# A change to a kernel

A Trainium2 kernel in raw Bass. Each change is traced through the code before it is run; then its result is given, and at the end why.

## The inputs

From the reference program:

~~~python
kernel_name = 'mk_seq_postln_d1_jaxref_r4_c45933'
_drawn_inputs = setup_inputs
def setup_inputs(seed: int=0):
    np.random.seed(seed)
    _w = jnp.asarray
    def _L0_attn_setup():
        import jax, jax.numpy as jnp
        import numpy as np
        K_FACTOR = 0.5
        key = jax.random.key(seed)
        k1, k2, k3, k4 = jax.random.split(key, 4)
        B, S, H, I = (1, 512, 1024, 2752)
        x = jax.random.normal(k1, (B, S, H), dtype=jnp.float32)
        w_gate = jax.random.normal(k2, (I, H), dtype=jnp.float32) * 0.02
        w_up = jax.random.normal(k3, (I, H), dtype=jnp.float32) * 0.02
        w_down = jax.random.normal(k4, (H, I), dtype=jnp.float32) * 0.02
        return {'x': x, 'w_gate': w_gate, 'w_up': w_up, 'w_down': w_down}
    _L0_attn_in = _L0_attn_setup()
    def _L0_ffn_setup():
        import jax, jax.numpy as jnp
        import numpy as np
        LORA_SCALING = 1.0 / 2.0
        def _qlora_linear(x, wq, A, B):
            w = jnp.tile(wq, (1, 4))
            base = x @ w.T
            lora = x @ A.T @ B.T
            return base + lora * LORA_SCALING
        key = jax.random.key(seed)
        ks = jax.random.split(key, 10)
        d, h, r = (1024, 2752, 2)
        return {'x': jax.random.normal(ks[0], (16, 1, d), dtype=jnp.float32), 'w1q': jax.random.normal(ks[1], (h, d // 4), dtype=jnp.float32) * 0.02, 'a1': jax.random.normal(ks[2], (r, d), dtype=jnp.float32) * 0.02, 'b1': jax.random.normal(ks[3], (h, r), dtype=jnp.float32) * 0.02, 'w3q': jax.random.normal(ks[4], (h, d // 4), dtype=jnp.float32) * 0.02, 'a3': jax.random.normal(ks[5], (r, d), dtype=jnp.float32) * 0.02, 'b3': jax.random.normal(ks[6], (h, r), dtype=jnp.float32) * 0.02, 'w2q': jax.random.normal(ks[7], (d, h // 4), dtype=jnp.float32) * 0.02, 'a2': jax.random.normal(ks[8], (r, h), dtype=jnp.float32) * 0.02, 'b2': jax.random.normal(ks[9], (d, r), dtype=jnp.float32) * 0.02}
    _L0_ffn_in = _L0_ffn_setup()
    _d = {'L0_attn_x': _L0_attn_in['x'], 'L0_attn_w_gate': _L0_attn_in['w_gate'], 'L0_attn_w_up': _L0_attn_in['w_up'], 'L0_attn_w_down': _L0_attn_in['w_down'], 'L0_ffn_w1q': _L0_ffn_in['w1q'], 'L0_ffn_a1': _L0_ffn_in['a1'], 'L0_ffn_b1': _L0_ffn_in['b1'], 'L0_ffn_w3q': _L0_ffn_in['w3q'], 'L0_ffn_a3': _L0_ffn_in['a3'], 'L0_ffn_b3': _L0_ffn_in['b3'], 'L0_ffn_w2q': _L0_ffn_in['w2q'], 'L0_ffn_a2': _L0_ffn_in['a2'], 'L0_ffn_b2': _L0_ffn_in['b2']}
    _x0 = _d['L0_attn_x']
    _d['L0_attn_x'] = jax.random.normal(jax.random.fold_in(jax.random.key(seed), 1), (2, 1024, 1024), dtype=_x0.dtype)
    del _x0
    return _d
def setup_inputs(seed=0):
    import zlib
    import numpy as np
    out = dict(_drawn_inputs(seed))
    spreads = {}
    factors = {'L0_ffn_a1': 8.0,
     'L0_ffn_b1': 8.0,
     'L0_ffn_a3': 8.0,
     'L0_ffn_b3': 8.0,
     'L0_ffn_a2': 8.0,
     'L0_ffn_b2': 8.0}
    for name, (base, spread) in spreads.items():
        noise = np.random.default_rng([zlib.crc32(name.encode()), seed]).standard_normal(out[name].shape)
        drawn = base * np.exp(spread * noise) if base else spread * noise
        out[name] = jnp.asarray(drawn.astype(out[name].dtype))
    for name, factor in factors.items():
        out[name] = (out[name] * factor).astype(out[name].dtype)
    return out
~~~

## The kernel

This version passes the check below. Parts that the changes do not touch are left out, as marked.

~~~python
from contextlib import ExitStack
import concourse.bass as bass
from concourse import mybir
F32 = mybir.dt.float32
F32R = mybir.dt.float32r
I8 = mybir.dt.int8
I32 = mybir.dt.int32
ALU = mybir.AluOpType
ACT = mybir.ActivationFunctionType
AX = mybir.AxisListType
P = 128
TOK, H, I = 2048, 1024, 2752
TB = 512
NB = TOK // TB
# ... lines 15 to 36 stand in the diff
IQ = I // Q4
CQ = -(-IQ // P)
LASTQ = IQ - (CQ - 1) * P
HALF = P // 2
PAIR = HALF + LASTQ
R = 2
# ... lines 43 to 45 left out
LR = 96
NW2 = 2 * CQ
UP = 32
QUAD = (0, UP, 2 * UP, 3 * UP)
# ... lines 50 to 75 stand in the diff
    return Q4 if c < CQ - 1 else Q4 // 2
def number(h, p, bb):
    return 2 * PAIRS * h + 2 * p + bb
def ends(p):
    return p % 2 == 1 or p == PAIRS - 1
# ... lines 81 to 83 left out
class Steps:
    def __init__(self, eng, sem):
        self.eng, self.sem, self.base, self.n, self.outer = eng, sem, 0, 0, []
    def mark(self, ins):
        ins.then_inc(self.sem, 1)
        self.n += 1
        return self
    def done(self):
        self.eng.wait_ge(self.sem, self.base + self.n)
    def done_apart(self, passed):
        self.done()
        self.eng.sem_inc(passed, 1)
    def loop(self, i, per):
        self.outer.append((self.base, self.n))
        self.base, self.n = self.base + self.n + i * per, 0
    def end(self, per, count):
        assert self.n == per, (self.n, per)
        base, n = self.outer.pop()
        self.base, self.n = base, n + per * count
def program(nc, xT, xtok, wg, wu, wd, w13, w2, a13, a2, b1, b3, b2, out):
    x1 = nc.dram_tensor("x1", (NB, P, NT, H), F32, kind="Internal").ap()
    with ExitStack() as ctx:
# ... lines 106 to 112 left out
        at = {"next": start}
# ... lines 114 to 124 left out
        hTh = sb("hTh", [P, NC, TB], F32R, 4)
        hTl = sb("hTl", [P, NC, TB], F32R, 4)
        s0 = sb("s0", [P, NT * I], F32, 4, offset=at["hTh"])
        w0 = sb("w0", [P, NT * I], F32, 4, offset=at["hTl"])
        xTh = sb("xTh", [P, KH, TB], F32R, 4)
        xTl = sb("xTl", [P, KH, TB], F32R, 4)
        wh = sb("wh", [P, RING * CW], F32R, 4)
        wl = sb("wl", [P, RING * CW], F32R, 4)
        x_in_place = sb("x_in_place", [P, KH, TB], F32, 4, offset=at["xTl"])
        w_in_place = sb("w_in_place", [P, RING * CW], F32, 4, offset=at["wl"])
# ... lines 135 to 137 left out
        ident = sb("ident", [P, P], F32, 4)
# ... lines 139 to 232 left out
        banks = [bank(f"bank{i}") for i in range(8)]
        raw_in = [sem(f"raw_in{i}") for i in range(RING)]
        w13_in = [[sem(f"w13_in{i}{w}") for w in range(2)] for i in range(2)]
        x_raw = [sem(f"x_raw{i}") for i in range(KH)]
        x_hi, x_lo = sem("x_hi"), sem("x_lo")
        w2_raw = [sem(f"w2_raw{i}") for i in range(NW2)]
        w2_hi, w2_lo = sem("w2_hi"), sem("w2_lo")
        hi_done, lo_done, pe_used = sem("hi_done"), sem("lo_done"), sem("pe_used")
# ... lines 241 to 243 left out
        t_done, t_hi, t_lo = sem("t_done"), sem("t_hi"), sem("t_lo")
# ... lines 245 to 261 left out
        passed_dve, passed_pool, passed_pe, passed_sp = (
            sem("passed_dve"), sem("passed_pool"), sem("passed_pe"), sem("passed_sp"))
        exact_s = sem("exact_s")
        consts, dve_s, act_s, pool_s = sem("consts"), sem("dve_s"), sem("act_s"), sem("pool_s")
        block = ctx.enter_context(nc.Block())
        FRONT, BACK = slice(0, NT - 1), slice(NT - 1, NT)
# ... lines 268 to 303 stand in the diff
                sp.dma_start(y[:, :, :], xtok[b, :, :, :]).then_inc(x_in, 16)
            load_gate(0)
# ... lines 306 to 312 stand in the diff
                load_up(b)
            def load_w2():
                sp.wait_ge(pe_used, LAST_D)
                for d in range(NW2):
                    rows = rows_of(d // 2)
                    sp.dma_start(w2_in_place[0:rows, d // 2, (d % 2) * 512:(d % 2 + 1) * 512],
                                 w2[d // 2, 0:rows, (d % 2) * 512:(d % 2 + 1) * 512]).then_inc(w2_raw[d], 16)
            def load_small():
                sp.wait_ge(t_done, NC * NB)
                sp.dma_start(a13s[:, :, :], a13).then_inc(small_in, 16)
                sp.dma_start(a2raw[:, :, :], a2).then_inc(small_in, 16)
            def load_b():
                sp.wait_ge(b_zero, 2)
                for g in range(3):
                    for i, src in enumerate((b1, b3, b1, b3)):
                        r0 = UP * i + R * g
                        sp.dma_start(braw[r0:r0 + R, :], src).then_inc(b_in, 16)
                    for i in range(2):
                        r0 = 32 * g + R * i
                        sp.dma_start(b2raw[r0:r0 + R, :], b2).then_inc(b_in, 16)
            def load_xa(b, t):
                sp.wait_ge(x1_out, 16 * NT * (b + 1))
                i = NT * b + t
                if i >= 2:
                    sp.sem_inc(passed_sp, 1)
                    sp.wait_ge(x1t_done, i - 1)
                sp.sem_inc(passed_sp, 1)
                sp.dma_start(xa[:, i % 2, :], x1[b, :, t, :]).then_inc(xa_in[i % 2], 16)
            def load_13(h, p):
                n = PAIRS * h + p
                if n >= 2:
                    sp.wait_ge(w13_used, n - 1)
                else:
                    sp.wait_ge(pe_used, LAST_D + 2 * Y_ROWS)
                if h and p < 2:
                    sp.sem_inc(passed_sp, 1)
                    sp.wait_ge(out_done, 16 * NT * (2 * h - 1))
                for w in range(2):
                    sp.sem_inc(passed_sp, 1)
                    sp.dma_start(w13_in_place[:, n % 2, w, :], w13[p, w, :, :]).then_inc(w13_in[n % 2][w], 16)
            def load_y(b):
                if b % 2 == 0:
                    sp.wait_ge(w13_used, PAIRS * (b // 2 + 1))
                    sp.sem_inc(passed_sp, 1)
                    for i in range(2):
                        sp.dma_start(ya[i][:, :, :], x1[b, :, 2 * i:2 * i + 2, :]).then_inc(y_in[0], 16)
                else:
                    if b == 1:
                        sp.wait_ge(x1_out, 16 * NT * NB)
                    else:
# ... lines 363 to 369 stand in the diff
                    load_small()
                if d == 7:
                    load_xa(0, 0)
# ... lines 373 to 396 left out
            sp.wait_ge(out_done, 16 * NT * NB)
        @block.gpsimd
        def _(pool):
            nc.gpsimd.memset(ident[:], 0.0).then_inc(pool_s, 1)
            pool.wait_ge(pool_s, 1)
            nc.gpsimd.affine_select(out=ident[:], in_=ident[:], compare_op=ALU.not_equal, fill=1.0, base=0,
                                    pattern=[[-1, P]], channel_multiplier=1).then_inc(consts, 1)
            nc.gpsimd.iota(iota8[:], pattern=[[1, 8]], base=0, channel_multiplier=0,
# ... lines 405 to 407 left out
            def less(hi, lo, landed, done):
                nc.gpsimd.tensor_tensor(lo, landed, hi.bitcast(F32), ALU.subtract).then_inc(done, 1)
            def low(n, hi, lo, landed):
# ... lines 411 to 431 stand in the diff
                    if b == 1 and KH <= i < KH + NT:
                        gate_times_up(NJ - 1, i - KH)
            def inv_std(n, whole=slice(0, NT)):
# ... lines 435 to 456 stand in the diff
                    filled = 2
                    def fill(part, value):
                        nonlocal filled
# ... lines 460 to 469 left out
                                fill(part[p0:p0 + n, i:i + 1], old[i])
                    pool.sem_inc(split_ready, 1)
                    fill(sel[:, :, :].bitcast(F32), 0.0)
# ... lines 473 to 480 stand in the diff
            def low_13(h, p):
                n = PAIRS * h + p
# ... lines 483 to 490 left out
            def pairs(h):
                for p in range(PAIRS):
                    if p < PAIRS - 1:
# ... lines 494 to 511 left out
        def _(act):
            st = Steps(act, act_s)
# ... lines 514 to 525 stand in the diff
            def evac(b, j):
                for t in range(NT):
# ... lines 528 to 548 stand in the diff
                for r in range(ROUNDS):
                    act.wait_ge(probe, ROUNDS * b + r + 1)
                    for t in (2, 3):
                        for h in range(2):
                            st.done()
                            ins = nc.scalar.activation(junka[:, :], v[:, t, h * (I // 2):(h + 1) * (I // 2)], ACT.Sign,
                                                       bias=negt[:, t:t + 1], accum_out=ssum[:, t - 2, h:h + 1])
                            st.mark(ins)
# ... lines 557 to 559 left out
                    act.sem_inc(signs, 1)
                    for _ in range(behind):
                        piece()
            def turned(b, j, p):
                for m, c in enumerate(SETS[j]):
# ... lines 565 to 575 stand in the diff
                    if j == 1:
                        norm(b - 1)
# ... lines 578 to 586 left out
            def send_tile(n, t, whole, dst, sent):
                act.wait_ge(norm_done, NT * n + t + 1)
                act.dma_start(dst, whole).then_inc(sent, 16)
# ... lines 590 to 595 left out
            def copy_u(j):
                for t in range(NT):
# ... lines 598 to 620 stand in the diff
                        if i == 2 and j:
                            evac(1, j - 1)
                        if i == 2 and j == 0:
                            copy_u(NJ - 1)
                        if 1 <= j <= NJ - 2 and i == 5:
# ... lines 626 to 639 stand in the diff
                up(b)
            gate_1()
            down_then_up(1)
# ... lines 643 to 660 stand in the diff
                    act.wait_ge(w2_raw[e], 16)
                    nc.scalar.copy(w2h[0:rows, c, sl], w2_in_place[0:rows, c, sl]).then_inc(w2_hi, 1)
            def high_13(h, p):
                n = PAIRS * h + p
                for w in range(2):
                    act.wait_ge(w13_in[n % 2][w], 16 * (n // 2 + 1))
                    if n == 0 and w == 0:
                        act.wait_ge(pe_used, USED2)
                    nc.scalar.copy(w13h[:, n % 2, w, :], w13_in_place[:, n % 2, w, :]).then_inc(w13_hi, 1)
# ... lines 670 to 678 left out
            def high_q(h, c, bb):
                rows = rows_of(c)
                act.wait_ge(f_done, FOLDS * h + 2 * c + bb + 1)
                nc.scalar.copy(hqh[bb][0:rows, c, :], fold[bb][0:rows, c, :]).then_inc(qh_done, 1)
# ... lines 683 to 736 left out
        def _(dve):
# ... lines 738 to 741 left out
            dve.sem_inc(g_freed, 8)
            dve.sem_inc(u_freed, 8)
            dve.wait_ge(consts, 2)
            def step(ins):
                st.mark(ins)
# ... lines 747 to 777 left out
            def search(b, meanwhile=None):
# ... lines 779 to 837 left out
                dve.sem_inc(passed_dve, 1)
# ... lines 839 to 841 left out
                with dve.Else():
                    dve.sem_inc(exact_s, EXACT)
                es.base, es.n = es.base + EXACT, 0
            def exact():
# ... lines 846 to 871 left out
                for t in range(NT):
                    es.mark(V.memset(carry[:], 0.0))
                    with dve.Fori(0, I // EW) as j:
# ... lines 875 to 890 left out
                        es.end(7, I // EW)
                es.done_apart(passed_dve)
                assert es.n == EXACT
            def take_down(b1):
                dve.wait_ge(x_in, 16 * (b1 + 1))
                for n in range(2):
                    for t in range(NT):
# ... lines 898 to 904 stand in the diff
            def norm_sums(n, tile, tiles=range(NT), whole=slice(0, NT)):
                for t in tiles:
# ... lines 907 to 910 left out
                if tiles[-1] == whole.stop - 1:
                    st.done()
                    if n:
                        dve.wait_ge(norm_done, NT * min(n, 2 * NB - 1))
                        dve.sem_inc(passed_dve, 1)
                    V.tensor_scalar(ve[:, whole], mv[:, whole, 1], EPS, None, ALU.add).then_inc(ve_ready, 1)
            def norm_bias(n, whole=slice(0, NT)):
# ... lines 918 to 920 left out
            def masked(b, j):
                for t in range(NT):
                    s, g = v[:, t, cols(j)], sgn[:, t, cols(j)]
# ... lines 924 to 928 left out
            def take_up(b):
                masked(b, 0)
                for j in range(NJ):
                    for t in range(NT):
                        s = v[:, t, cols(j)]
                        st.done()
# ... lines 935 to 941 stand in the diff
                    if j == 0:
                        norm_bias(b - 1)
                    turned(b, j, j % 2)
# ... lines 945 to 952 stand in the diff
            def mask_w0(j):
                for t in range(NT):
                    w = w0[:, in_chunk(j, t)]
                    dve.wait_ge(w0_ready, 4 * j + t + 1)
                    V.scalar_tensor_tensor(out=w, in0=v[:, t, cols(j)], scalar=tc[:, 0, t:t + 1], in1=w,
# ... lines 958 to 961 left out
            for j in range(NJ - 2):
                take_gate(1, j)
                turned(0, j, j % 2)
# ... lines 965 to 988 left out
            def fold_x(b, t):
                i = NT * b + t
                dve.wait_ge(x1t_ready, 2 * (i + 1))
                if b >= 2 and t == 0:
                    dve.wait_ge(uu_done, 4 * PAIRS)
# ... lines 994 to 998 left out
                tt = slice(t * P, (t + 1) * P)
# ... lines 1000 to 1002 left out
            def low_rank_x(b):
# ... lines 1004 to 1012 left out
                dve.sem_inc(l_ready, 1)
            def pair(h, p, bb):
# ... lines 1015 to 1023 left out
                if p % 2 == 0:
                    ins = V.tensor_tensor(total, h2[0:rows, 0, :], h2[0:rows, 1, :], ALU.add)
                else:
                    step(V.tensor_tensor(total, total, h2[0:rows, 0, :], ALU.add))
                    st.done()
                    ins = V.tensor_tensor(total, total, h2[0:rows, 1, :], ALU.add)
                if ends(p):
                    ins.then_inc(f_done, 1)
# ... lines 1032 to 1062 left out
            def take_out(b, t):
                if t == 0:
                    dve.wait_ge(y_in[b % 2], (32, 16)[b % 2] * (b // 2 + 1))
                for n in range(2):
                    dve.wait_ge(e_done, 2 * NT * b + 2 * t + n + 1)
                    s = y_tile(b, t)[:, n * 512:(n + 1) * 512]
                    V.tensor_tensor(s, banks[2 * (t % 2) + n][:, :], s, ALU.add).then_inc(e_evac, 1)
# ... lines 1070 to 1080 left out
            def second(b):
                low_rank_h(b)
                last = b == NB - 1
# ... lines 1084 to 1106 left out
        def _(pe):
            pe.wait_ge(consts, 2)
            def three(dst, ah, al, bh, bl, start, stop):
                nc.tensor.matmul(dst, ah, bh, start=start, stop=False)
# ... lines 1111 to 1131 stand in the diff
            def turn(b, j, p):
# ... lines 1133 to 1146 stand in the diff
                pe.sem_inc(passed_pe, 1)
            def silu_taken(b, n):
                pe.wait_ge(g_freed, 4 * NJ * (b + 1) + n)
                pe.sem_inc(passed_pe, 1)
            def copied(n):
                pe.wait_ge(u0_copied, n)
            def gate(b):
# ... lines 1154 to 1156 left out
                for j in range(NJ):
                    if b and j < 2:
                        turned(b - 1, NJ - 2 + j)
                    chunk(b, gate_at(b), j, g_done, lambda t: pe.wait_ge(g_freed, 4 * NJ * b + 4 * j + t + 1),
                          inside if b and j == 0 else None, j == 0)
            def gate_1():
# ... lines 1163 to 1167 left out
                def inside(j, i):
                    if i == 1 and j:
                        pe.wait_ge(g_freed, 4 * NJ + 4 * j + 8)
                        pe.sem_inc(passed_pe, 1)
# ... lines 1172 to 1175 left out
                for j in range(NJ):
                    if j >= 2:
                        turned(0, j - 2 if j < NJ - 1 else j - 1)
                    chunk(1, gate_at(1), j, g_done, lambda t: freed(j, t), lambda i: inside(j, i), j == 0)
                turned(0, NJ - 1)
            def up_0():
                for j in range(NJ):
                    chunk(0, up_at(0), j, u_done,
                          lambda t: silu_taken(0, 4 * j + t + 1) if j < 2 else copied(4 * (j - 2) + t + 1))
            def up(b):
                def waits(j, t):
                    if j < 2:
                        bank = 4 * j + t
                        pe.wait_ge(d_evac, 8 * (b - 1) + 4 * (bank % 2) + bank // 2 + 1)
# ... lines 1190 to 1214 stand in the diff
            up_0()
            for b in range(1, NB):
                if b == 1:
# ... lines 1218 to 1223 left out
            down(NB - 1, lambda bank: turned(NB - 1, NJ - 2 if bank < 4 else NJ - 1))
            def turn_x(i):
# ... lines 1226 to 1230 left out
                elif i == 2 * NT:
                    pe.wait_ge(h_done, 4 * PAIRS)
                else:
                    pe.wait_ge(x1t_ready, 2 * i)
                for k in range(KH):
                    bank = banks[4 * (i % 2) + 2 * (k // 4)] if i < 2 * NT else banks[5 + k // 4]
                    ins = nc.tensor.transpose(bank[:, (k % 4) * P:(k % 4 + 1) * P],
                                              xa[:, i % 2, k * P:(k + 1) * P], ident[:, :])
                ins.then_inc(x1t_done, 1)
            def low_rank(i):
# ... lines 1241 to 1243 left out
                pe.sem_inc(passed_pe, 1)
                if t == 0:
# ... lines 1246 to 1249 left out
                    pe.sem_inc(passed_pe, 1)
                for k in range(KH):
                    ins = nc.tensor.matmul(bank[0:LX, t * P:(t + 1) * P], a13s[:, k, :], x1T[:, i % 2, k, :],
                                           start=k == 0, stop=k == KH - 1)
                ins.then_inc(t1_done, 1)
            def pair(h, p, bb):
                s, c, rows, n = number(h, p, bb), p // 2, rows_of(p // 2), PAIRS * h + p
                if bb == 0:
                    pe.wait_ge(w13_lo, 2 * n + 2)
                    pe.sem_inc(passed_pe, 1)
                if p == 0:
                    pe.wait_ge(l_ready, 2 * h + bb + 1)
                    pe.sem_inc(passed_pe, 1)
# ... lines 1263 to 1269 left out
                    pe.sem_inc(passed_pe, 1)
                xh, xl = xsh[:, bb, :, :], xsl[:, bb, :, :]
                for i in range(2):
                    for w in range(2):
                        dst = banks[4 * (s % 2) + 2 * i + w][0:rows, :]
                        if p:
                            pe.wait_ge((s_done, h_done)[w], 2 * (s - 2) + i + 1)
                            pe.sem_inc(passed_pe, 1)
                        elif h and not bb:
                            pe.wait_ge(e_evac, 4 * NT - 3 + 2 * i + w)
                            pe.sem_inc(passed_pe, 1)
                        for k in range(KQ):
                            mm = slice(k * 256 + i * P, k * 256 + i * P + rows)
                            ins = three(dst, w13h[:, n % 2, w, mm], w13l[:, n % 2, w, mm], xh[:, k, :], xl[:, k, :],
                                        k == 0, False)
                if bb == 1:
                    ins.then_inc(w13_used, 1)
# ... lines 1287 to 1293 left out
            def low_rank_h(b):
                pe.wait_ge(acc_ready, b + 1)
                pe.sem_inc(passed_pe, 1)
                if b % 2 == 0:
                    pe.wait_ge(s_done, 2 * number(b // 2, PAIRS - 1, 1) + 1)
                else:
                    pe.wait_ge(t2_ready, b)
                pe.sem_inc(passed_pe, 1)
                for r in range(R):
                    nc.tensor.matmul(banks[4][0:LR, :], sel[:, r, :], acch[:, r, :], start=r == 0, stop=False)
                    ins = nc.tensor.matmul(banks[4][0:LR, :], sel[:, r, :], accl[:, b % 2, r, :], start=False, stop=r == R - 1)
                ins.then_inc(t2_done, 1)
            def down_2(b, t):
                h, bb = b // 2, b % 2
                if bb == 0 and t < 2:
                    pe.wait_ge(h_done, 2 * number(h, PAIRS - 1, 0) + 2)
                else:
                    pe.wait_ge(e_evac, 2 * (NT * b + t - 1))
                pe.sem_inc(passed_pe, 1)
                tt = slice(t * P, (t + 1) * P)
                for n in range(2):
                    w = slice(n * 512, (n + 1) * 512)
                    for c in range(CQ):
                        rows = rows_of(c)
                        if t == n == 0 and (c == CQ - 1 or c == 0):
                            pe.wait_ge(ql_done, FOLDS * h + 2 * (CQ - 1) + bb + (c == CQ - 1))
                            pe.sem_inc(passed_pe, 1)
# ... lines 1321 to 1329 left out
                if t == 0:
                    pe.wait_ge(t2_ready, b + 1)
                    pe.sem_inc(passed_pe, 1)
# ... lines 1333 to 1343 left out
            pe.wait_ge(w2_lo, NW2)
# ... lines 1345 to 1351 left out
def kernel(L0_attn_x, L0_attn_w_gate, L0_attn_w_up, L0_attn_w_down, L0_ffn_w1q, L0_ffn_a1, L0_ffn_b1, L0_ffn_w3q,
           L0_ffn_a3, L0_ffn_b3, L0_ffn_w2q, L0_ffn_a2, L0_ffn_b2):
    import numpy as np
    import concourse.bacc as bacc
    from concourse.bass_utils import run_bass_kernel_spmd as run
    x = np.asarray(L0_attn_x).reshape(TOK, H)
    def turned(a):
        return np.ascontiguousarray(np.asarray(a).T)
    xT = np.ascontiguousarray(x.reshape(NB, TB, KH, P).transpose(0, 3, 2, 1)).reshape(NB, P, KH * TB)
# ... lines 1361 to 1371 stand in the diff
        a = a.reshape(Q4, IQ, *rest)
        out = np.zeros((CQ, Q4, P, *rest), a.dtype)
        out[:CQ - 1] = a[:, :(CQ - 1) * P].reshape(Q4, CQ - 1, P, *rest).swapaxes(0, 1)
        flat = out[CQ - 1].reshape(Q4 * P, *rest)
# ... lines 1376 to 1378 left out
        return out.reshape(CQ, Q4 * P, *rest)
    w13 = np.stack([by_step(np.asarray(w).reshape(I, KQ, P)) for w in (L0_ffn_w1q, L0_ffn_w3q)])
    w13 = w13.transpose(1, 0, 3, 4, 2)
    pieces = np.zeros((PAIRS, 2, P, KQ, 2, P), w13.dtype)
    for m in range(STEPS):
        c, q, rows = place(m)
# ... lines 1385 to 1387 left out
    a2 = by_step(turned(L0_ffn_a2))
    a2p = np.zeros((P, STEPS, R), a2.dtype)
    for m in range(STEPS):
        c, q, rows = place(m)
        a2p[:rows, m] = a2[c, q * rows:(q + 1) * rows]
    w2 = np.zeros((CQ, P, H), a2.dtype)
    w2t = turned(L0_ffn_w2q)
    w2[:CQ - 1] = w2t[:(CQ - 1) * P].reshape(CQ - 1, P, H)
    for at in (0, HALF):
        w2[CQ - 1, at:at + LASTQ] = w2t[(CQ - 1) * P:]
    a13 = np.zeros((LX, KH, P), a2.dtype)
    for i, a in enumerate((L0_ffn_a1, L0_ffn_a3, L0_ffn_a1, L0_ffn_a3)):
# ... lines 1400 to 1406 stand in the diff
    aps = [nc.dram_tensor(n, a.shape, F32, kind="ExternalInput").ap() for n, a in arrays.items()]
    o = nc.dram_tensor("out_y", (NB, P, NT, H), F32, kind="ExternalOutput").ap()
    program(nc, *aps, o)
    r = run(nc, [arrays], core_ids=[0])
    return np.ascontiguousarray(r.results[0]["out_y"].transpose(0, 2, 1, 3)).reshape(2, 1024, 1024)
~~~

## The check

Each version is built for the chip and then run in the instruction-level simulator with its race detector on. The run must end, and the outputs must be finite and agree with the reference within bounds. A version can fail by a data race, a semaphore race, a deadlock, NaN or inf, wrong values, a read of memory that it has not written, or a refusal by the build. The simulator fills memory that was never written with NaN and refuses most reads of bytes that still belong to an earlier tile.

## Change 1, to the kernel above

~~~diff
--- before.py
+++ after.py
@@ -15,22 +15,25 @@
 NT = TB // P
 KH = H // P
 CW = 512
-NJ = -(-I // CW)
-LAST_W = I - (NJ - 1) * CW
+WIDTHS = (CW, CW, CW, CW, 384, 320)
+NJ = len(WIDTHS)
+FIRST = [sum(WIDTHS[:j]) for j in range(NJ)]
+assert sum(WIDTHS) == I
 EW = 344
 KEEP_FROM = I // 2
 NC = -(-I // P)
-LAST_ROWS = (I - (NC - 2) * P) // 2
+TAIL = I - (NC - 1) * P
 RING = 5
-SETS = [list(range(4 * j, min(4 * j + 4, NC))) for j in range(NJ)]
+SETS = [list(range(FIRST[j] // P, -(-(FIRST[j] + WIDTHS[j]) // P))) for j in range(NJ)]
 ROUNDS = 6
 BIG = 1.0e30
 EPS = 1e-5
-NP = 2 * NC
-assert NP == (NJ - 1) * KH + KH // 2
+NG = NJ * KH
+ND = 2 * NC
 Y_ROWS = NT * H // TB
 YC = NC - Y_ROWS
-D_ORDER = list(range(NC - 3, YC - 1, -1)) + [NC - 1, NC - 2] + list(range(YC - 1, -1, -1))
+D_ORDER = SETS[NJ - 2][::-1] + list(range(SETS[NJ - 2][0] - 1, YC - 1, -1)) + SETS[NJ - 1][::-1] + list(range(YC - 1, -1, -1))
+assert TAIL == P // 2 and sorted(D_ORDER) == list(range(NC))
 Q4 = 4
 HQ = H // Q4
 KQ = HQ // P
@@ -50,26 +53,16 @@
 LX = QUAD[-1] + 3 * R
 PAIRS = STEPS // 2
 FOLDS = 2 * CQ
-def rows_in(c):
-    return P if c < NC - 2 else LAST_ROWS
-def first_in(c):
-    return c * P if c < NC - 1 else I - LAST_ROWS
 def width(j):
-    return CW if j < NJ - 1 else LAST_W
-def pieces_in(j):
-    return KH if j < NJ - 1 else KH // 2
-def parts(j, i):
-    return (i,) if j < NJ - 1 else (2 * i, 2 * i + 1)
-def piece_cols(n):
-    return CW if n < KH * (NJ - 1) else 2 * LAST_W
+    return WIDTHS[j]
 def gate_at(b):
-    return 0 if b == 0 else 2 * NP + 3 * NP * (b - 1)
+    return 0 if b == 0 else 2 * NG + (2 * NG + ND) * (b - 1)
 def up_at(b):
-    return NP if b == 0 else gate_at(b) + 2 * NP
+    return NG if b == 0 else gate_at(b) + NG + ND
 def down_at(b):
-    return gate_at(b + 1) + (NP if b < NB - 1 else 0)
+    return gate_at(b + 1) + (NG if b < NB - 1 else 0)
 LAST_D = down_at(NB - 1)
-USED2 = LAST_D + NP
+USED2 = LAST_D + ND
 def rows_of(c):
     return P if c < CQ - 1 else PAIR
 def steps_of(c):
@@ -268,36 +261,40 @@
         def ring(n, cols=CW):
             return slice(n % RING * CW, n % RING * CW + cols)
         def in_chunk(j, t):
-            o = NT * CW * j + t * width(j)
+            o = NT * FIRST[j] + t * width(j)
             return slice(o, o + width(j))
         def cols(j):
-            return slice(j * CW, j * CW + width(j))
+            return slice(FIRST[j], FIRST[j] + width(j))
         @block.sync
         def _(sp):
-            def load(n, src, cols, rows=P):
+            def load(n, src, cols):
                 if n >= RING:
                     sp.wait_ge(pe_used, n - RING + 1)
                 sp.sem_inc(passed_sp, 1)
-                sp.dma_start(w_in_place[0:rows, ring(n, cols)], src).then_inc(raw_in[n % RING], 16)
+                sp.dma_start(w_in_place[:, ring(n, cols)], src).then_inc(raw_in[n % RING], 16)
             def load_gu(w, base, i):
-                load(base + i, w[i, :, 0:piece_cols(i)], piece_cols(i))
+                load(base + i, w[i, :, 0:width(i // KH)], width(i // KH))
+            def load_x(b, k):
+                if b:
+                    sp.wait_ge(pe_used, gate_at(b) - KH + k + 1)
+                sp.sem_inc(passed_sp, 1)
+                sp.dma_start(x_in_place[:, k, :], xT[b, :, k * TB:(k + 1) * TB]).then_inc(x_raw[k], 16)
             def load_gate(b):
-                base = gate_at(b)
-                for i in range(NP):
-                    load_gu(wg, base, i)
-                    if i >= KH // 2:
-                        continue
-                    if b:
-                        sp.wait_ge(pe_used, base - 4 + i + 1)
-                    for k in (2 * i, 2 * i + 1):
-                        sp.sem_inc(passed_sp, 1)
-                        sp.dma_start(x_in_place[:, k, :], xT[b, :, k * TB:(k + 1) * TB]).then_inc(x_raw[k], 16)
+                for i in range(NG):
+                    load_gu(wg, gate_at(b), i)
+                    if b == 0 and i < KH // 2:
+                        load_x(0, 2 * i)
+                        load_x(0, 2 * i + 1)
+                    if b and i < KH - 3:
+                        load_x(b, i + 3)
             def load_up(b):
-                for i in range(NP):
+                for i in range(NG):
                     load_gu(wu, up_at(b), i)
+                    if b < NB - 1 and i >= NG - 3:
+                        load_x(b + 1, i - (NG - 3))
             def load_d(b, d):
                 c, n = D_ORDER[d // 2], d % 2
-                load(down_at(b) + d, wd[first_in(c):first_in(c) + rows_in(c), n * 512:(n + 1) * 512], CW, rows_in(c))
+                load(down_at(b) + d, wd[c * P:(c + 1) * P, n * 512:(n + 1) * 512], CW)
             def x_tiles(b):
                 sp.wait_ge(pe_used, down_at(b) + 2 * Y_ROWS)
                 sp.sem_inc(passed_sp, 1)
@@ -306,7 +303,7 @@
             load_up(0)
             for b in range(1, NB):
                 load_gate(b)
-                for d in range(NP):
+                for d in range(ND):
                     load_d(b - 1, d)
                     if d == 28:
                         x_tiles(b - 1)
@@ -363,7 +360,7 @@
                         sp.wait_ge(out_done, 16 * NT * (b - 1))
                     sp.sem_inc(passed_sp, 1)
                     sp.dma_start(y[:, :, :], x1[b, :, :, :]).then_inc(y_in[1], 16)
-            for d in range(NP):
+            for d in range(ND):
                 if d == 5:
                     load_w2()
                 if d == 6:
@@ -411,21 +408,26 @@
                 pool.wait_ge(hi_done, n + 1)
                 less(hi, lo, landed, lo_done)
             def low_gu(base, i):
-                s = ring(base + i, piece_cols(i))
+                s = ring(base + i, width(i // KH))
                 low(base + i, wh[:, s], wl[:, s], w_in_place[:, s])
             def low_x(b, k):
                 pool.wait_ge(x_hi, KH * b + k + 1)
                 less(xTh[:, k, :], xTl[:, k, :], x_in_place[:, k, :], x_lo)
             def low_d(b, d):
-                n, rows = down_at(b) + d, rows_in(D_ORDER[d // 2])
+                n = down_at(b) + d
                 s = ring(n)
-                low(n, wh[0:rows, s], wl[0:rows, s], w_in_place[0:rows, s])
+                if D_ORDER[d // 2] < NC - 1:
+                    low(n, wh[:, s], wl[:, s], w_in_place[:, s])
+                else:
+                    pool.wait_ge(lo_done, n)
+                    low(n, wh[TAIL:P, s], wh[TAIL:P, s], w_in_place[TAIL:P, s])
+                    pool.wait_ge(lo_done, n + 1)
             def gate_times_up(j, t):
                 w = w0[:, in_chunk(j, t)]
                 pool.wait_ge(u0_copied, 4 * j + t + 1)
                 nc.gpsimd.tensor_tensor(w, w, s0[:, in_chunk(j, t)], ALU.mult).then_inc(w0_ready, 1)
             def low_gate(b):
-                for i in range(NP):
+                for i in range(NG):
                     if i < KH:
                         low_x(b, i)
                     low_gu(gate_at(b), i)
@@ -435,22 +437,20 @@
                 pool.wait_ge(ve_ready, n + 1)
                 nc.gpsimd.tensor_tensor(rstd[:, whole], ve[:, whole], mhalf[:, whole], ALU.pow).then_inc(rstd_ready, 1)
             low_gate(0)
-            for i in range(NP):
-                low_gu(NP, i)
+            for i in range(NG):
+                low_gu(up_at(0), i)
                 j, t = i // KH, i % KH - 3
-                if j and 0 <= t < NT and j < NJ - 1:
+                if j and 0 <= t < NT:
                     gate_times_up(j - 1, t)
-            for t in range(NT):
-                gate_times_up(NJ - 2, t)
             for b in range(1, NB):
                 low_gate(b)
-                for d in range(NP):
+                for d in range(ND):
                     low_d(b - 1, d)
-                for i in range(NP):
+                for i in range(NG):
                     low_gu(up_at(b), i)
                     if i == KH - 1:
                         inv_std(b - 1)
-            for d in range(NP):
+            for d in range(ND):
                 low_d(NB - 1, d)
                 if d == 4:
                     pool.wait_ge(t_done, NC * NB)
@@ -473,8 +473,8 @@
                     for r in range(R):
                         nc.gpsimd.memset(sel[:, r, :].bitcast(F32).rearrange("p (g k) -> p g k", g=3)[:, :, r:r + 1],
                                          1.0).then_inc(sel_ready, 1)
-                if d >= NP - NW2:
-                    e = d - (NP - NW2)
+                if d >= ND - NW2:
+                    e = d - (ND - NW2)
                     c, sl, rows = e // 2, slice((e % 2) * 512, (e % 2 + 1) * 512), rows_of(e // 2)
                     pool.wait_ge(w2_hi, e + 1)
                     less(w2h[0:rows, c, sl], w2l[0:rows, c, sl], w2_in_place[0:rows, c, sl], w2_lo)
@@ -514,12 +514,12 @@
             def high(landed, count, hi, piece):
                 act.wait_ge(landed, count)
                 nc.scalar.copy(hi, piece).then_inc(hi_done, 1)
-            def high_ring(n, cols, rows=P):
-                high(raw_in[n % RING], 16 * (n // RING + 1), wh[0:rows, ring(n, cols)], w_in_place[0:rows, ring(n, cols)])
+            def high_ring(n, cols):
+                high(raw_in[n % RING], 16 * (n // RING + 1), wh[:, ring(n, cols)], w_in_place[:, ring(n, cols)])
             def high_gu(base, i):
-                high_ring(base + i, piece_cols(i))
+                high_ring(base + i, width(i // KH))
             def high_d(b, d):
-                high_ring(down_at(b) + d, CW, rows_in(D_ORDER[d // 2]))
+                high_ring(down_at(b) + d, CW)
             def high_x(b, k):
                 act.wait_ge(x_raw[k], 16 * b + 16)
                 nc.scalar.copy(xTh[:, k, :], x_in_place[:, k, :]).then_inc(x_hi, 1)
@@ -528,21 +528,19 @@
                     if t < NT - 1:
                         act.wait_ge(g_done, 3 * NJ * b + 3 * j + t + 1)
                     else:
-                        act.wait_ge(pe_used, gate_at(b) + KH * j + pieces_in(j))
+                        act.wait_ge(pe_used, gate_at(b) + KH * (j + 1))
                     if b == 1:
                         act.wait_ge(u_freed, 8 + 4 * j + t + 1)
                     dst = s0[:, in_chunk(j, t)] if b == 0 else v[:, t, cols(j)]
                     nc.scalar.activation(dst, banks[4 * (j % 2) + t][:, 0:width(j)], ACT.Silu).then_inc(g_freed, 1)
             def gate(b):
                 for j in range(NJ):
-                    for i in range(pieces_in(j)):
+                    for i in range(KH):
                         if j == 0:
                             high_x(b, i)
                         high_gu(gate_at(b), KH * j + i)
                         if i == 2 and j:
                             evac(b, j - 1)
-                        if b >= 2 and j == 0 and i == 1:
-                            turned(b - 1, NJ - 2, 0)
                         if b >= 2 and j == 0 and i == KH - 1:
                             turned(b - 1, NJ - 1, 1)
             def search(b, piece, behind=1):
@@ -565,11 +563,10 @@
                     act.wait_ge(t_done, NC * b + c + 1)
                     if c == YC and b:
                         act.wait_ge(x1_out, 16 * NT * b)
-                    rows = rows_in(c)
-                    nc.scalar.copy(hTh[0:rows, c, :], banks[4 * p + m][0:rows, :]).then_inc(t_hi, 1)
+                    nc.scalar.copy(hTh[:, c, :], banks[4 * p + m][:, :]).then_inc(t_hi, 1)
             def up(b):
                 for j in range(NJ):
-                    for i in range(pieces_in(j)):
+                    for i in range(KH):
                         high_gu(up_at(b), KH * j + i)
                         if i == KH - 1 and j:
                             turned(b, j - 1, (j - 1) % 2)
@@ -598,23 +595,23 @@
                     if t < NT - 1:
                         act.wait_ge(u_done, 3 * j + t + 1)
                     else:
-                        act.wait_ge(pe_used, NP + KH * j + pieces_in(j))
+                        act.wait_ge(pe_used, up_at(0) + KH * (j + 1))
                     nc.scalar.copy(w0[:, in_chunk(j, t)], banks[4 * (j % 2) + t][:, 0:width(j)]).then_inc(u0_copied, 1)
             def up_0(i):
-                high_gu(NP, i)
+                high_gu(up_at(0), i)
                 if i % KH == 2 and i >= KH:
                     copy_u(i // KH - 1)
             gate(0)
             for i in range(3):
                 up_0(i)
             evac(0, NJ - 1)
-            ahead = iter(range(3, NP))
+            ahead = iter(range(3, NG))
             search(0, lambda: up_0(next(ahead)), 2)
             for i in ahead:
                 up_0(i)
             def gate_1():
                 for j in range(NJ):
-                    for i in range(pieces_in(j)):
+                    for i in range(KH):
                         if j == 0:
                             high_x(1, i)
                         high_gu(gate_at(1), KH * j + i)
@@ -626,14 +623,13 @@
                             turned(0, j - 1, (j - 1) % 2)
                         if j == NJ - 1 and i == 1:
                             turned(0, NJ - 2, 1)
+                        if j == NJ - 1 and i == 5:
+                            turned(0, NJ - 1, 0)
             def down_then_up(b):
-                for d in range(2):
+                for d in range(3):
                     high_d(b - 1, d)
-                if b == 1:
-                    turned(0, NJ - 1, 0)
-                high_d(b - 1, 2)
                 evac(b, NJ - 1)
-                ahead = iter(range(3, NP))
+                ahead = iter(range(3, ND))
                 search(b, lambda: high_d(b - 1, next(ahead)))
                 for d in ahead:
                     high_d(b - 1, d)
@@ -643,18 +639,16 @@
             for b in range(2, NB):
                 gate(b)
                 down_then_up(b)
-            for d in range(NP):
+            for d in range(ND):
                 high_d(NB - 1, d)
-                if d == 1:
-                    turned(NB - 1, NJ - 2, 0)
                 if d == 2:
                     turned(NB - 1, NJ - 1, 1)
                 if d == 29:
                     act.wait_ge(b_in, 16 * 18)
                     nc.scalar.mul(b13[0:LX, :], braw[0:LX, :], LORA).then_inc(b_ready, 1)
                     nc.scalar.mul(b2s[0:LR, :], b2raw[0:LR, :], LORA).then_inc(b_ready, 1)
-                if d >= NP - NW2 - 2 and d < NP - 2:
-                    e = d - (NP - NW2 - 2)
+                if d >= ND - NW2 - 2 and d < ND - 2:
+                    e = d - (ND - NW2 - 2)
                     if e == 0:
                         act.wait_ge(t_done, NC * NB)
                     c, sl, rows = e // 2, slice((e % 2) * 512, (e % 2 + 1) * 512), rows_of(e // 2)
@@ -898,7 +892,7 @@
                         if t < NT - 1:
                             dve.wait_ge(d_done, 6 * b1 + 3 * n + t + 1)
                         else:
-                            dve.wait_ge(pe_used, down_at(b1) + NP - 1 + n)
+                            dve.wait_ge(pe_used, down_at(b1) + ND - 1 + n)
                         s = y[:, t, n * 512:(n + 1) * 512]
                         V.tensor_tensor(s, banks[2 * t + n][:, :], s, ALU.add).then_inc(d_evac, 1)
                 dve.wait_ge(d_evac, 8 * (b1 + 1))
@@ -935,7 +929,7 @@
                         if t < NT - 1:
                             dve.wait_ge(u_done, 3 * NJ * b + 3 * j + t + 1)
                         else:
-                            dve.wait_ge(pe_used, up_at(b) + KH * j + pieces_in(j))
+                            dve.wait_ge(pe_used, up_at(b) + KH * (j + 1))
                         V.tensor_tensor(s, banks[4 * (j % 2) + t][:, 0:width(j)], s, ALU.mult).then_inc(u_freed, 1)
                     if j < NJ - 1:
                         masked(b, j + 1)
@@ -945,8 +939,11 @@
             def turned(b, j, p):
                 if b == 0:
                     dve.wait_ge(t_done, SETS[j][-1] + 1)
+                if b == 0 and j == NJ - 1:
+                    step(V.memset(hTl[TAIL:P, NC - 1, :].bitcast(F32), 0.0))
+                    st.done()
                 for m, c in enumerate(SETS[j]):
-                    rows = rows_in(c)
+                    rows = P if c < NC - 1 else TAIL
                     dve.wait_ge(t_hi, NC * b + c + 1)
                     V.tensor_tensor(hTl[0:rows, c, :], banks[4 * p + m][0:rows, :],
                                     hTh[0:rows, c, :].bitcast(F32), ALU.subtract).then_inc(t_lo, 1)
@@ -1111,21 +1108,20 @@
                 nc.tensor.matmul(dst, ah, bl, start=False, stop=False)
                 return nc.tensor.matmul(dst, al, bh, start=False, stop=stop)
             def chunk(b, base, j, done, first_waits, inside=None, takes_x=False):
-                for i in range(pieces_in(j)):
+                for i in range(KH):
                     n = base + KH * j + i
                     pe.wait_ge(lo_done, n + 1)
                     if takes_x:
                         pe.wait_ge(x_lo, KH * b + i + 1)
-                    for m, k in enumerate(parts(j, i)):
-                        w = slice(n % RING * CW + m * LAST_W, n % RING * CW + m * LAST_W + width(j))
-                        for t in range(NT):
-                            if k == 0:
-                                first_waits(t)
-                            tt = slice(t * P, (t + 1) * P)
-                            ins = three(banks[4 * (j % 2) + t][:, 0:width(j)], xTh[:, k, tt], xTl[:, k, tt], wh[:, w],
-                                        wl[:, w], k == 0, k == KH - 1)
-                            if k == KH - 1 and t < NT - 1:
-                                ins.then_inc(done, 1)
+                    w = ring(n, width(j))
+                    for t in range(NT):
+                        if i == 0:
+                            first_waits(t)
+                        tt = slice(t * P, (t + 1) * P)
+                        ins = three(banks[4 * (j % 2) + t][:, 0:width(j)], xTh[:, i, tt], xTl[:, i, tt], wh[:, w],
+                                    wl[:, w], i == 0, i == KH - 1)
+                        if i == KH - 1 and t < NT - 1:
+                            ins.then_inc(done, 1)
                     ins.then_inc(pe_used, 1)
                     if inside is not None:
                         inside(i)
@@ -1133,14 +1129,14 @@
                 pe.wait_ge(u_freed, 8 + 4 * NJ * b + 4 * (j + 1))
                 pe.sem_inc(passed_pe, 1)
                 for m, c in enumerate(SETS[j]):
-                    rows = rows_in(c)
                     for t in range(NT):
-                        if b == 0:
-                            o = in_chunk(j, t).start + first_in(c) - j * CW
-                            h = w0[:, o:o + rows]
-                        else:
-                            h = v[:, t, first_in(c):first_in(c) + rows]
-                        ins = nc.tensor.transpose(banks[4 * p + m][0:rows, t * P:(t + 1) * P], h, ident[:, :])
+                        for first, rows in ((c * P, P),) if c < NC - 1 else ((I - P, P), (c * P, TAIL)):
+                            if b == 0:
+                                o = in_chunk(j, t).start + first - FIRST[j]
+                                h = w0[:, o:o + rows]
+                            else:
+                                h = v[:, t, first:first + rows]
+                            ins = nc.tensor.transpose(banks[4 * p + m][0:rows, t * P:(t + 1) * P], h, ident[:, :])
                     ins.then_inc(t_done, 1)
             def turned(b, j):
                 pe.wait_ge(t_lo, NC * b + SETS[j][-1] + 1)
@@ -1190,25 +1186,28 @@
                         pe.sem_inc(passed_pe, 1)
                     pe.wait_ge(u_freed, 4 * NJ * b + 4 * j + t + 1)
                 def inside(j, i):
-                    if j and i == (3 if j < NJ - 1 else 1):
+                    if j and i == 3:
                         turn(b, j - 1, (j - 1) % 2)
                 for j in range(NJ):
                     if j >= 2:
                         turned(b, j - 2)
                     chunk(b, up_at(b), j, u_done, lambda t: waits(j, t), lambda i: inside(j, i))
             def down(b, bank_waits):
-                for d in range(NP):
+                for d in range(ND):
                     c, n = D_ORDER[d // 2], d % 2
-                    rows = rows_in(c)
                     pe.wait_ge(lo_done, down_at(b) + d + 1)
                     w = ring(down_at(b) + d)
                     for t in range(NT):
                         if d < 2 and t >= 2 or d == t == 0:
                             bank_waits(2 * t + n)
                         tt = slice(t * P, (t + 1) * P)
-                        ins = three(banks[2 * t + n][:, :], hTh[0:rows, c, tt], hTl[0:rows, c, tt],
-                                    wh[0:rows, w], wl[0:rows, w], d < 2, d >= NP - 2)
-                        if d >= NP - 2 and t < NT - 1:
+                        dst, first, last = banks[2 * t + n][:, :], d < 2, d >= ND - 2
+                        if c < NC - 1:
+                            ins = three(dst, hTh[:, c, tt], hTl[:, c, tt], wh[:, w], wl[:, w], first, last)
+                        else:
+                            nc.tensor.matmul(dst, hTh[:, c, tt], wh[:, w], start=first, stop=False)
+                            ins = nc.tensor.matmul(dst, hTl[:, c, tt], wh[:, w], start=False, stop=last)
+                        if last and t < NT - 1:
                             ins.then_inc(d_done, 1)
                     ins.then_inc(pe_used, 1)
             gate(0)
@@ -1361,11 +1360,9 @@
     xtok = np.ascontiguousarray(x.reshape(NB, NT, P, H).transpose(0, 2, 1, 3))
     def by_piece(w):
         w = np.asarray(w).T.reshape(KH, P, I)
-        out = np.zeros((NP, P, CW), w.dtype)
+        out = np.zeros((NG, P, CW), w.dtype)
         for j in range(NJ):
-            for i in range(pieces_in(j)):
-                n = KH * j + i
-                out[n, :, :piece_cols(n)] = np.concatenate([w[k][:, j * CW:j * CW + width(j)] for k in parts(j, i)], 1)
+            out[KH * j:KH * (j + 1), :, :width(j)] = w[:, :, FIRST[j]:FIRST[j] + width(j)]
         return out
     def by_step(a):
         rest = a.shape[1:]
@@ -1400,7 +1397,7 @@
         for g in range(3):
             a13[UP * i + R * g:UP * i + R * (g + 1)] = np.asarray(a).reshape(R, KH, P)
     arrays = {"in_xT": xT, "in_xtok": xtok, "in_wg": by_piece(L0_attn_w_gate), "in_wu": by_piece(L0_attn_w_up),
-              "in_wd": turned(L0_attn_w_down), "in_w13": pieces.reshape(PAIRS, 2, P, KQ * 2 * P), "in_w2": w2,
+              "in_wd": np.concatenate([turned(L0_attn_w_down), turned(L0_attn_w_down)[I - TAIL:]]), "in_w13": pieces.reshape(PAIRS, 2, P, KQ * 2 * P), "in_w2": w2,
               "in_a13": np.ascontiguousarray(a13.transpose(2, 1, 0)), "in_a2": a2p,
               "in_b1": low_b(L0_ffn_b1), "in_b3": low_b(L0_ffn_b3), "in_b2": turned(L0_ffn_b2)}
     nc = bacc.Bacc("TRN2", target_bir_lowering=False, num_devices=1)
~~~

### Trace

1. Hunks in order.
 - Constants: `WIDTHS`, `FIRST`, `TAIL`, `SETS`, `NG`, `ND`, `D_ORDER`. The piece helpers go, and the `*_at` bases use NG and ND.
 - `in_chunk`, `cols`, and SP loads of `w_in_place` and `x_in_place`. `load_x` spreads x over the up and gate loads. `x_tiles` sits in an ND loop.
 - Pool: `low_gu`, `low_d` with a tail branch on `wh[TAIL:P]`, and the `gate_times_up` schedule.
 - ACT: widths, full-row `hTh` copies, and moved `turned` calls.
 - DVE: the `pe_used` targets, a memset of `hTl[TAIL:P, NC - 1]`, and `rows`.
 - PE: `chunk`, `turn` with two transposes for chunk 21, `up`, and `down` with two matmuls for chunk 21.
 - Host: `by_piece`, and `in_wd` with 64 extra rows.

2. Constants. FIRST = 0, 512, 1024, 1536, 2048, 2432. NC = 22 and TAIL = 2752 − 2688 = 64. SETS[4] = 16..18 and SETS[5] = 19..21. NG = 48 and ND = 44. Y_ROWS = 8 and YC = 14, so D_ORDER = 18,17,16,15,14,21,20,19,13..0. Both asserts hold. The first eight entries are exactly {14..21}, so `down_at(b) + 2 * Y_ROWS` still means that those eight are consumed.

3. Piece numbers. Gate 0 is 0..47 and up 0 is 48..95. For b = 1, gate is 96..143, down(0) is 144..187 and up is 188..235, and `gate_at(2)` = 236. `up_at(3)` = 376 + 92 = 468 and LAST_D = 516. They are contiguous.

4. Does the uneven chunk layout break the overlay of s0/w0 with hTh/hTl? Chunk 4 holds elements 8192..9727, which are hT chunks 16..18. Chunk 5 holds 9728..11007, inside hT chunks 19..21 (9728..11263). Chunks 0..3 match four hT chunks each. DVE's `dve.wait_ge(t_done, SETS[j][-1] + 1)` therefore protects exactly the w0 chunk that it overwrites. On ACT, `act.wait_ge(t_done, NC * b + c + 1)` follows the multiply that read s0. Closed.

5. x loads. `load_x(b, k)` waits for `gate_at(b) - KH + k + 1`. For b = 1, k = 0 this is 89, the count after piece 88, which is chunk 5, i = 0 of up(0) and the last reader of xTh/xTl row 0. For k = 7 it is 96.
 Could the SP order deadlock? At up(0), i = 45, the weight load n = 93 waits for 89, as x row 0 does. At gate, i = 4, n = 100 waits for 96, as x row 7 does. Neither wait needs a piece that lies behind it. Each k is loaded once per b (0..2 in up, 3..7 in gate). ACT waits `x_raw[k]` ≥ 16b + 16 before reading.

6. Ring pieces. SP writes `width(i // KH)` columns, ACT and Pool read the same width, and PE reads `ring(n, width(j))`. Chunk 5 uses 320 columns throughout, so no stale or unwritten column is read. Reuse is held by `pe_used` ≥ n − 4.

7. The tail weights. `in_wd` has 2816 rows = 22·128, so `wd[2688:2816]` is in bounds and holds the 64 tail rows twice. ACT writes the high part of all 128 rows of `wh`. For chunk 21, Pool's `low(n, wh[TAIL:P, s], wh[TAIL:P, s], w_in_place[TAIL:P, s])` waits `hi_done` n + 1 and writes landed − hi over the upper hi rows, one element onto itself.
 PE waits `lo_done` n + 1, after Pool's write. All 128 rows of `wl` keep raw data, but `down` never reads `wl` for c = 21.
 Does `pool.wait_ge(lo_done, n)` hang? Each piece increments lo_done once, and n increments are already queued ahead, so it is met. The trailing wait is met by the op itself.

8. The tail activations. PE transposes columns 2624..2751 into rows 0..127, then columns 2688..2751 into rows 0..63. Rows 64..127 hold columns 2688..2751 from the first transpose, so both halves are the tail. Offsets in w0 are start + 192..320 and start + 256..320, inside 320.
 Does the second write accumulate on the first? A first-flag write overwrites, and it clears only bits of the quadrants it touches, not data, as the Trainium skill's PSUM page says. The transpose's flag is the builder's; ordinary transposes into banks left full by matmuls need the same overwrite. PE writes land in issue order by the same page.

9. The product for c = 21. The first matmul gives hi·whi over rows 0..63 and hi·wlo over rows 64..127. The second gives lo·whi plus hTl's upper half times wlo, and that half must be zero.
 Who writes it? `step(V.memset(hTl[TAIL:P, NC - 1, :].bitcast(F32), 0.0))`, at b = 0 only, after t_done ≥ 22, so no transpose still reads w0 there. `st.done()` completes it before the t_lo increments that PE waits on.
 Does it survive to b = 1..3? `turned` later writes only `hTl[0:64, 21]`. The y tile shares chunks 14..21 with one of the two. ACT's `if c == YC and b: act.wait_ge(x1_out, 16 * NT * b)` guards the hTh copy, which points to hTh. The allocation of y is left out. On the printed lines the zeros stay.

10. Bank and `turned` schedule. In `up`, j = 5 now has eight pieces, so `turned(b, j - 1, (j - 1) % 2)` at i = 7 covers set 4 with p = 0. The removed calls in `gate` (i == 1) and in the last down (d == 1) were for that set, so each set is copied once. PE issues `turn(b, 4, 0)` in chunk 5 after i = 3. ACT at i = 7 needs the load of piece 47, hence pieces 0..42 used, which come before that turn. DVE's `turned(b, 4)` waits for t_hi while from DVE PE's chunk 5 needs only earlier u_freed and t_lo. No cycle.

11. `gate_1`. `turned(0, 5, 0)` moves to j = 5, i = 5. PE's `inside(5, 1)` waits g_freed 24 + 20 + 8 = 52, given by `evac(1, 4)` at ACT's i = 2, before the new call. The turn also needs u_freed 32, from masking w0 chunk 5. Its data come from Pool at gate pieces 8..11. The exact PE turn lines and DVE's order there are left out. In the old order too, ACT's copy of set 5 came before `evac(1, NJ - 1)`, so the masking cannot depend on that evac. Piece 45's load needs pieces 0..40 only. Closed as far as printed.

12. The first block's up. Pool calls `gate_times_up(j - 1, t)` for j = 1..5 at i = 8j + 3..8j + 6. ACT's `copy_u(j - 1)` comes at 8j + 2, and PE has finished chunk j − 1 from pieces already lowered. Set 5 follows in `low_gate(1)` at i = 8..11, after `copy_u(5)` at ACT's i = 2. The order 0..5 matches the w0_ready counts.

13. The last down. Bank 0 waits `turned(3, 4)`, so chunk 18 exists for d = 0. Bank 4 at d = 0, t = 2 waits `turned(3, 5)`, before chunk 21 at d = 10. ACT copies set 5 at d = 2 without needing down pieces beyond the ring. Starts are at chunk 18 and stops at chunk 0, both in the three-matmul branch.

14. Weighing. No certain fault appears. The riskiest new access is PE's read of `hTl[64:128, 21]` in every block. It is closed by the memset and its `st.done()`, and by later writes confined to `hTl[0:rows]`. The remaining risk is in left-out lines, namely y's placement and the order in `gate_1`. The forecast is a pass.

Verdict before the run: it passes the check (chance of passing: 79 in 100).

### Result

The version passed the check. It also gave the right result on a Trainium2 chip.

## Why change 1 passed

A near version failed with a data race:

~~~text
RaceCondition: Serialization hazard (Pool instruction with Q7 core 4 reading SBUF partitions 64-79 then Pool instruction with Q7 core 0 reading SBUF partitions 64-79): the earlier instruction is Pool instruction #203 and engine Pool is only synchronized with Pool instructions through #199 when the current instruction issues; two Q7 cores both reading, or both writing, the same 16 SBUF partitions at the same time can corrupt data and hang the Pool engine (seen on trn2 hardware). Make the Pool engine wait for the earlier instruction's completion before it issues the current one.
Earlier instruction:
[cut]
~~~

From that version to this one:

~~~diff
--- before.py
+++ after.py
@@ -420,5 +420,7 @@
                     low(n, wh[:, s], wl[:, s], w_in_place[:, s])
                 else:
+                    pool.wait_ge(lo_done, n)
                     low(n, wh[TAIL:P, s], wh[TAIL:P, s], w_in_place[TAIL:P, s])
+                    pool.wait_ge(lo_done, n + 1)
             def gate_times_up(j, t):
                 w = w0[:, in_chunk(j, t)]
~~~

The place most likely to break is Pool's tail subtract in `low_d`: `low(n, wh[TAIL:P, s], wh[TAIL:P, s], w_in_place[TAIL:P, s])` starts at partition 64, while its neighbours start at 0. Q7 cores are counted from the operand's start, so core 4 serves partitions 64-79 in a full-row subtract and core 0 serves them in the tail subtract. Consecutive Pool instructions do not hold the cores back from each other, as the Trainium skill's GPSIMD page says. The rule that two cores both reading, or both writing, the same 16 partitions must be kept apart comes from the message.

The near version had neither wait. Its message names that pairing, core 4 then core 0 on partitions 64-79, with the earlier one #203 and Pool synchronized only through #199 when the later one issues. Instruction #203 is likely the full-row `less` just before a tail piece; the message does not name the source line.

`pool.wait_ge(lo_done, n)` requires all n earlier subtracts, pieces 0 to n - 1, to have completed. `pool.wait_ge(lo_done, n + 1)` completes the tail subtract before the next full-row one, the opposite change of map; removing only that wait was not run. The kernel before the change sliced every ring piece from row 0 (`wh[0:rows, s]`), so core and partitions agreed between these subtracts.

The chip run also gave the right result.

The trace in hindsight. The forecast was right. Step 7 came nearest: it quoted the tail subtract and showed that both waits can be met, but treated them only as possible hangs and never asked what they order. The change of core map at start partition 64, the hazard that the near version's run exposes, was not considered; step 14 ranked the read of `hTl[64:128, 21]` highest instead. One detail of step 5 is too broad: the split of the x loads, 0..2 in up and 3..7 in gate, holds for b = 1..3 only, since `load_gate(0)` loads all eight rows of block 0. 

Step 8 assumed the transpose's flag, step 9 left y's placement open, and step 11 rested on left-out PE and DVE lines. The pass and the right chip result settle these for the outcome.

To carry over. When a Pool instruction is moved to a start partition other than its neighbours', map the Q7 cores from each operand's start and check for a completion wait both before and after it wherever different cores touch the same 16 partitions.
